# A change to a kernel

A Trainium2 kernel in Tile for eight cores. Each change is traced through the code before it is run; then its result is given, and at the end why.

## The inputs

From the reference program:

~~~python
kernel_name = 'mk_flamingo_gated_d1_seqx_r8_330a80'
~~~

The reference program's inputs, by name, type and shape, before any split over the cores:

~~~text
x: bfloat16 [8, 128, 128]
ctx_1024: bfloat16 [8, 128, 128]
g_xattn: bfloat16 [1]
g_ffn: bfloat16 [1]
L0_xattn_Wq: bfloat16 [128, 128]
L0_xattn_Wk: bfloat16 [128, 128]
L0_xattn_Wv: bfloat16 [128, 128]
L0_xattn_Wo: bfloat16 [128, 128]
L0_ffn_ln_gamma: bfloat16 [128]
L0_ffn_ln_beta: bfloat16 [128]
L0_ffn_router_w: bfloat16 [8, 128]
L0_ffn_gate_up_w: bfloat16 [8, 768, 128]
L0_ffn_down_w: bfloat16 [8, 128, 384]
L0_ffn_shared_gate_up_w: bfloat16 [256, 128]
L0_ffn_shared_down_w: bfloat16 [128, 128]
~~~

## The kernel

This version passes the check below.

~~~python
import concourse.bass as bass
import concourse.tile as tile
from concourse import mybir
from concourse.libnrt import (
    PhysicalAddress,
    get_dma_mask_from_physical,
    logical_to_physical_core_id,
)
F32 = mybir.dt.float32
F32R = mybir.dt.float32r
BF16 = mybir.dt.bfloat16
U32 = mybir.dt.uint32
ACT = mybir.ActivationFunctionType
ALU = mybir.AluOpType
AX = mybir.AxisListType
B = 8
S = 128
D = 128
E = 8
EPS = 1e-5
NEG = -1e9
SCALE = 8 ** -0.5
FOLD = float((1.0 + EPS) ** -0.5)
def input_shard_spec():
    return {
        "x": (("core_a", "core_b", "hbm"), None, None),
        "ctx_1024": (("core_a", "core_b", "hbm"), None, None),
    }
def kernel(tc: tile.TileContext, ins: dict, outs: list) -> None:
    nc = tc.nc
    out = outs[0]
    s, g, sp = nc.scalar, nc.gpsimd, nc.sync
    with tc.sbuf_pool(name="cst", bufs=1) as cst, tc.psum_pool(name="ps", bufs=1) as ps:
        def bank(tag, shape, dt, name):
            return ps.tile(shape, dt, name=name, tag=tag)
        def sb(shape, dt, name):
            return cst.tile(shape, dt, name=name)
        near = sb([96, 512], BF16, "near")
        far = sb([128, 512], BF16, "far")
        mine = sb([128, 128], BF16, "mine")
        with tc.manual_schedule():
            _compute(tc, ins, nc, bank, sb, mine)
        arrived = [tc.alloc_semaphore("arrived_near"), tc.alloc_semaphore("arrived_far")]
        gathered = [tc.alloc_semaphore("gathered_near"), tc.alloc_semaphore("gathered_far")]
        sent = tc.alloc_semaphore("sent")
        with tc.tile_critical(done={(gathered[0], 1): [near], (gathered[1], 1): [far, mine]}):
            for arm in g.switch_core_id(n=128):
                rank = arm.logical % 8
                root = PhysicalAddress.from_phys(
                    logical_to_physical_core_id(arm.logical - rank, arm.node_id_4), arm.pa.node_id)
                total = [0, 0]
                for r in range(1, 8):
                    src = PhysicalAddress.from_phys(
                        logical_to_physical_core_id(arm.logical - rank + r, arm.node_id_4), arm.pa.node_id)
                    m = get_dma_mask_from_physical(src.phys, root.phys)
                    half, slot = (0, near[32 * r - 32:32 * r, :]) if r < 4 else (1, far[32 * r - 128:32 * r - 96, :])
                    total[half] += 4 * m.bit_count()
                    if r == rank:
                        for a in range(4):
                            g.remote_dma(
                                slot[:, 128 * a:128 * a + 128], mine[32 * a:32 * a + 32, :],
                                remote_sem=arrived[half], local_sem=sent,
                                pid=root.pnc, routing_id=root.rid, dma_engine_mask=m)
                        g.memset(near[:].bitcast(F32), 0.0).then_inc(gathered[0], 1)
                        g.memset(far[:].bitcast(F32), 0.0).then_inc(gathered[1], 1)
                        g.wait_ge(sent, 4 * m.bit_count())
                if rank == 0:
                    g.wait_ge(arrived[0], total[0])
                    g.nop().then_inc(gathered[0], 1)
                    g.wait_ge(arrived[1], total[1])
                    g.nop().then_inc(gathered[1], 1)
        s.dma_start(out=out[0].rearrange("(p a) d -> a p d", a=4), in_=mine[:])
        sp.dma_start(out=out[1:4].rearrange("r (p a) d -> (r p) (a d)", a=4), in_=near[:])
        sp.dma_start(out=out[4:8].rearrange("r (p a) d -> (r p) (a d)", a=4), in_=far[:])
def _compute(tc, ins, nc, bank, sb, mine):
    v, s, g, pe, sp = nc.vector, nc.scalar, nc.gpsimd, nc.tensor, nc.sync
    x_sb = sb([128, 128], BF16, "x_sb")
    ctx_sb = sb([128, 128], BF16, "ctx_sb")
    wq = sb([128, 128], BF16, "wq")
    wk_ = sb([128, 128], BF16, "wk_")
    wv = sb([128, 128], BF16, "wv")
    wo = sb([128, 128], BF16, "wo")
    rw = sb([8, 128], BF16, "rw")
    vecs = sb([128, 4], BF16, "vecs")
    gb = sb([128, 128], BF16, "gb")
    brow = sb([1, 128], BF16, "brow")
    sp.dma_start(out=x_sb[:], in_=ins["x"][0])
    s.dma_start(out=ctx_sb[:], in_=ins["ctx_1024"][0])
    s.preload_act_table_set("natural_log_exp_and_others")
    s.dma_start(out=rw[:], in_=ins["L0_ffn_router_w"][:, :])
    sp.dma_start(out=wk_[:], in_=ins["L0_xattn_Wk"][:, :])
    sp.dma_start(out=wv[:], in_=ins["L0_xattn_Wv"][:, :])
    with nc.allow_non_contiguous_dma(reason="per-partition vectors"):
        sp.dma_start(out=vecs[:, 0:1], in_=ins["L0_ffn_ln_gamma"][:].unsqueeze(1))
    dif = sb([128, 128], F32, "dif")
    g.iota(dif[:], pattern=[[1, 128]], base=0, channel_multiplier=-1, allow_small_or_imprecise_dtypes=True)
    g.dma_start(out=wq[:], in_=ins["L0_xattn_Wq"][:, :])
    with nc.allow_non_contiguous_dma(reason="per-partition vectors"):
        g.dma_start(out=vecs[:, 2:3], in_=ins["g_xattn"][:].partition_broadcast(128))
        g.dma_start(out=vecs[:, 3:4], in_=ins["g_ffn"][:].partition_broadcast(128))
        g.dma_start(out=wo[:], in_=ins["L0_xattn_Wo"][:, :])
        g.dma_start(out=vecs[:, 1:2], in_=ins["L0_ffn_ln_beta"][:].unsqueeze(1))
        g.dma_start(out=gb[:], in_=ins["L0_ffn_ln_gamma"][:].partition_broadcast(128))
        g.dma_start(out=brow[:], in_=ins["L0_ffn_ln_beta"][:].unsqueeze(0))
    guT = sb([128, 1, 6144], BF16, "guT")
    sguT = sb([128, 1, 256], BF16, "sguT")
    dnT = sb([128, 3, 1024], BF16, "dnT")
    sdnT = sb([128, 1, 128], BF16, "sdnT")
    gu = ins["L0_ffn_gate_up_w"][:, :, :].rearrange("e f d -> (e f) d")
    dn = ins["L0_ffn_down_w"][:, :, :].rearrange("e d f -> (e d) f")
    for kind, i in (("h", 0), ("g", 0), ("d", 0), ("g", 1), ("g", 2), ("g", 3), ("s", 0), ("d", 1)):
        if kind == "g":
            sp.dma_start_transpose(out=guT[:, :, 1536 * i:1536 * i + 1536], in_=gu[1536 * i:1536 * i + 1536, :])
        elif kind == "d":
            sp.dma_start_transpose(out=dnT[:, :, 512 * i:512 * i + 512], in_=dn[512 * i:512 * i + 512, :])
        elif kind == "h":
            sp.dma_start_transpose(out=sguT[:], in_=ins["L0_ffn_shared_gate_up_w"][:, :])
        else:
            sp.dma_start_transpose(out=sdnT[:], in_=ins["L0_ffn_shared_down_w"][:, :])
    epst = sb([128, 1], F32, "epst")
    ident = sb([128, 128], BF16, "ident")
    neg_ident = sb([128, 128], BF16, "neg_ident")
    perm = sb([128, 128], BF16, "perm")
    mask_qk = sb([128, 128], BF16, "mask_qk")
    mask_kq = sb([128, 128], BF16, "mask_kq")
    sel = sb([128, 4], F32, "sel")
    vf = sb([128, 4, 4, 8], F32, "vf")
    vxp = sb([128, 2, 4, 160], BF16, "vxp")
    ones_e = sb([128, 4, 32], BF16, "ones_e")
    mean_c = sb([128, 1], BF16, "mean_c")
    ones_r = sb([1, 128], BF16, "ones_r")
    oner = sb([1, 128], F32, "oner")
    epsr = sb([1, 1], F32, "epsr")
    identr = sb([128, 128], F32R, "identr")
    gbf = sb([128, 128], F32, "gbf")
    xw = sb([128, 144], F32R, "xw")
    v.memset(epst[:], EPS)
    v.memset(mean_c[:], 1.0 / 128)
    v.memset(ones_r[:], 1.0)
    v.memset(oner[:], 1.0)
    v.memset(epsr[:], EPS * EPS / (1.0 + EPS))
    dif_p = dif[:].rearrange("k (p a) -> k a p", a=4)
    v.tensor_scalar(
        out=perm[:].rearrange("k (a p) -> k a p", a=4), in0=dif_p, scalar1=0.0, scalar2=None, op0=ALU.is_equal)
    v.tensor_scalar(out=mask_qk[:], in0=dif[:], scalar1=0.0, scalar2=NEG, op0=ALU.is_gt, op1=ALU.mult)
    v.tensor_scalar(out=ident[:], in0=dif[:], scalar1=0.0, scalar2=None, op0=ALU.is_equal)
    v.tensor_scalar(
        out=mask_kq[:].rearrange("k (a p) -> k a p", a=4), in0=dif_p, scalar1=0.0, scalar2=NEG,
        op0=ALU.is_lt, op1=ALU.mult)
    v.tensor_scalar(out=neg_ident[:], in0=ident[:], scalar1=-1.0, scalar2=None, op0=ALU.mult)
    v.tensor_scalar(out=xw[:, 0:128], in0=ident[:], scalar1=-1.0 / 128, scalar2=None, op0=ALU.add)
    v.tensor_reduce(
        out=sel[:].unsqueeze(2), in_=ident[:].rearrange("p (g j c) -> p j g c", g=4, j=4),
        axis=AX.XY, op=ALU.max)
    v.memset(ones_e[:], 0.0)
    for b in range(4):
        v.memset(ones_e[:, b, 8 * b:8 * b + 8], 1.0)
    v.memset(vxp[:, :, :, 0:128], 0.0)
    io = sb([128, 8], F32, "io")
    g.iota(io[:], pattern=[[1, 8]], base=0, channel_multiplier=0, allow_small_or_imprecise_dtypes=True)
    g.tensor_copy(out=identr[:], in_=ident[:])
    g.remote_dma_hostgen_rebase()
    sps = []
    for gi in range(4):
        t = bank(f"A{gi}", [128, 4, 128], F32, f"sps{gi}")
        pe.matmul(t[:], lhsT=perm[:], rhs=mask_qk[:].unsqueeze(1).to_broadcast([128, 4, 128]), start=True, stop=False)
        sps.append(t)
    stp = {}
    ST_BANK = {0: "B0", 1: "B2", 2: "B3", 3: "B1"}
    def st_bank(gi):
        stp[gi] = bank(ST_BANK[gi], [128, 4, 128], F32, f"stp{gi}")
    def st_mask(gi, j0=0, j1=4):
        pe.matmul(
            stp[gi][:, j0:j1, :], lhsT=ident[:],
            rhs=mask_kq[:].unsqueeze(1).to_broadcast([128, j1 - j0, 128]), start=j0 == 0, stop=False)
    def keep_warm(t, n):
        for _ in range(n):
            pe.matmul(t[:, 0, :], lhsT=ident[:], rhs=mask_qk[:], start=True, stop=True)
    pcw = bank("B0", [128, 2, 128], BF16, "pcw")
    pwq = bank("B1", [128, 128], BF16, "pwq")
    pxn = bank("B2", [128, 128], F32, "pxn")
    pk = bank("B3", [128, 4, 128], F32, "pk")
    st = sb([128, 6], F32, "st")
    mv = sb([128, 2], F32, "mv")
    rstd = sb([128, 1], F32, "rstd")
    xn = sb([128, 128], BF16, "xn")
    cT = sb([128, 2, 128], BF16, "cT")
    wqT = sb([128, 128], BF16, "wqT")
    wvT = sb([128, 128], BF16, "wvT")
    wo_p = sb([128, 128], F32R, "wo_p")
    ow = sb([128, 392], F32R, "ow")
    vecf = sb([128, 2], F32, "vecf")
    rwT = sb([128, 8], F32R, "rwT")
    rwTg = sb([128, 8], F32R, "rwTg")
    betb = sb([128, 128], F32R, "betb")
    xnT = sb([128, 128], BF16, "xnT")
    kx = sb([128, 4, 128], BF16, "kx")
    qT = sb([128, 128], BF16, "qT")
    tg = sb([128, 2], F32, "tg")
    v.bn_stats(out=st[:], in_=x_sb[:])
    v.bn_aggr(out=mv[:], in_=st[:])
    s.activation(out=rstd[:], in_=mv[:, 1:2], func=ACT.Ln, bias=epst[:])
    s.activation(out=rstd[:], in_=rstd[:], func=ACT.Exp, scale=-0.5)
    v.tensor_scalar(out=xn[:], in0=x_sb[:], scalar1=mv[:, 0:1], scalar2=rstd[:], op0=ALU.subtract, op1=ALU.mult)
    pe.transpose(pcw[:, 0, :], ctx_sb[:], ident[:])
    keep_warm(pk, 1)
    pe.transpose(pcw[:, 1, :], wk_[:], ident[:])
    s.copy(out=cT[:], in_=pcw[:])
    keep_warm(pk, 1)
    pe.transpose(pwq[:], wq[:], ident[:])
    s.copy(out=wqT[:], in_=pwq[:])
    keep_warm(pk, 2)
    prw = bank("B0", [128, 8], F32, "prw")
    pe.matmul(prw[:], lhsT=rw[:], rhs=ident[0:8, 0:8], start=True, stop=True)
    s.copy(out=rwT[:], in_=prw[:])
    pe.matmul(pxn[:], lhsT=xn[:], rhs=perm[:], start=True, stop=True)
    pe.matmul(pk[:, 0, :], lhsT=cT[:, 1, :], rhs=cT[:, 0, :], start=True, stop=True)
    s.copy(out=xnT[:], in_=pxn[:])
    v.tensor_tensor(
        out=kx[:],
        in0=pk[:, 0, :].unsqueeze(1).to_broadcast([128, 4, 128]),
        in1=sel[:].unsqueeze(2).to_broadcast([128, 4, 128]),
        op=ALU.mult,
    )
    pwv = bank("B1", [128, 128], BF16, "pwv")
    pe.transpose(pwv[:], wv[:], ident[:])
    s.copy(out=wvT[:], in_=pwv[:])
    st_bank(0)
    st_mask(0, 0, 3)
    pq = bank("B2", [128, 128], F32, "pq")
    pe.matmul(pq[:], lhsT=wqT[:], rhs=xnT[:], start=True, stop=True)
    st_mask(0, 3, 4)
    st_bank(3)
    st_mask(3, 0, 3)
    s.activation(out=tg[:], in_=vecs[:, 2:4], func=ACT.Exp, scale=2.0)
    s.copy(out=qT[:], in_=pq[:])
    v.tensor_scalar(out=tg[:], in0=tg[:], scalar1=1.0, scalar2=None, op0=ALU.add)
    v.reciprocal(out=tg[:], in_=tg[:])
    v.tensor_scalar(out=tg[:], in0=tg[:], scalar1=-2.0, scalar2=1.0, op0=ALU.mult, op1=ALU.add)
    v.tensor_scalar(
        out=wo_p[:].rearrange("p (j g c) -> p j g c", g=4, j=4),
        in0=wo[:].rearrange("p (g j c) -> p j g c", g=4, j=4), scalar1=tg[:, 0:1], scalar2=None, op0=ALU.mult)
    pv_ = bank("B3", [128, 128], F32, "pv_")
    pe.matmul(pv_[:], lhsT=cT[:, 0, :], rhs=wvT[:], start=True, stop=True)
    s.copy(out=vf[:], in_=pv_[:].rearrange("p (g j c) -> p j g c", g=4, j=4))
    vhi = vxp[:, 0].rearrange("p j (g c) -> p j g c", c=40)[:, :, :, 0:8]
    vlo = vxp[:, 1].rearrange("p j (g c) -> p j g c", c=40)[:, :, :, 0:8]
    g.tensor_copy(out=vecf[:], in_=vecs[:, 0:2])
    g.tensor_scalar(out=vecf[:, 0:1], in0=vecf[:, 0:1], scalar1=FOLD, scalar2=None, op0=ALU.mult)
    g.tensor_tensor(out=rwTg[:], in0=rwT[:], in1=vecf[:, 0:1].to_broadcast([128, 8]), op=ALU.mult)
    g.tensor_copy(out=betb[:], in_=vecf[:, 1:2].to_broadcast([128, 128]))
    g.tensor_copy(out=vhi, in_=vf[:])
    g.tensor_tensor(out=vlo, in0=vf[:], in1=vhi, op=ALU.subtract)
    mrow = sb([128, 16], BF16, "mrow")
    pT = sb([128, 16, 128], BF16, "pT")
    for gi in range(4):
        r = slice(32 * gi, 32 * gi + 32)
        pe.matmul(sps[gi][:], lhsT=qT[r, :], rhs=kx[r], start=False, stop=True, tile_position=(32 * gi, 0))
    st_mask(3, 3, 4)
    st_bank(1)
    st_mask(1)
    st_bank(2)
    st_mask(2)
    for j in range(4):
        for gi in range(4):
            r = slice(32 * gi, 32 * gi + 32)
            pe.matmul(
                stp[gi][:, j, :], lhsT=kx[r, j, :], rhs=qT[r, :], start=False, stop=False,
                tile_position=(32 * gi, 0))
    HALVES = {gi: [(0, 4)] for gi in range(4)}
    for gi in range(4):
        for j0, j1 in HALVES[gi]:
            v.tensor_reduce(
                out=mrow[:, 4 * gi + j0:4 * gi + j1], in_=sps[gi][:, j0:j1, :], axis=AX.X, op=ALU.max)
    def sub_max_pe(gi, j0=0, j1=4):
        for j in range(j0, j1):
            h = 4 * gi + j
            pe.matmul(
                stp[gi][:, j, :], lhsT=mrow[:, h:h + 1].to_broadcast([128, 128]), rhs=neg_ident[:],
                start=False, stop=j == 3)
    def sub_max_act(gi, j0=0, j1=4):
        s.activation(
            out=pT[:, 4 * gi + j0:4 * gi + j1, :], in_=stp[gi][:, j0:j1, :], func=ACT.Exp, scale=SCALE)
    def sub_max(gi):
        for half in HALVES[gi]:
            sub_max_pe(gi, *half)
            sub_max_act(gi, *half)
    den = bank("A1", [128, 128], F32, "den")
    num = bank("A2", [128, 128], F32, "num")
    acc = bank("A3", [128, 128], F32, "acc")
    def pv(gi):
        for part in range(3):
            for j in range(4):
                r = slice(32 * j, 32 * j + 32)
                p = pT[:, 4 * gi + j, :]
                if part == 0:
                    pe.matmul(
                        den[r, :], lhsT=ones_e[:, gi, :], rhs=p, start=gi == 0, stop=gi == 3,
                        tile_position=(0, 32 * j))
                else:
                    pe.matmul(
                        num[r, :], lhsT=vxp[:, part - 1, j, 32 * gi:32 * gi + 32], rhs=p,
                        start=gi == 0 and part == 1, stop=gi == 3 and part == 2, tile_position=(0, 32 * j))
    htg = sb([128, 2], F32, "htg")
    sub_max_pe(0)
    pwc = bank("A0", [128, 16], F32, "pwc")
    pe.matmul(pwc[:, 0:8], lhsT=xw[:, 0:128], rhs=rwTg[:], start=True, stop=True)
    pe.matmul(pwc[:, 8:16], lhsT=betb[:], rhs=rwT[:], start=True, stop=True)
    sub_max_act(0)
    s.copy(out=xw[:, 128:144], in_=pwc[:])
    g.tensor_scalar(out=htg[:], in0=tg[:, 1:2].to_broadcast([128, 2]), scalar1=0.5, scalar2=None, op0=ALU.mult)
    g.tensor_scalar(out=gbf[:], in0=gb[:], scalar1=FOLD, scalar2=None, op0=ALU.mult)
    sub_max(1)
    sub_max(2)
    pwo = bank("A0", [128, 392], F32, "pwo")
    pe.matmul(pwo[:, 0:136], lhsT=wo_p[:], rhs=xw[:, 0:136], start=True, stop=True)
    pe.matmul(pwo[:, 136:264], lhsT=x_sb[:], rhs=perm[:], start=True, stop=True)
    pe.matmul(pwo[:, 264:392], lhsT=wo_p[:], rhs=identr[:], start=True, stop=True)
    sub_max(3)
    pv(0)
    pv(1)
    pv(2)
    s.copy(out=ow[:, 0:264], in_=pwo[:, 0:264])
    warm = bank("B0", [128, 4, 128], F32, "warm")
    pv(3)
    x1T = bank("B2", [128, 128], F32, "x1T")
    x1 = bank("B1", [128, 136], F32, "x1")
    pe.matmul(acc[:], lhsT=perm[:], rhs=x_sb[:], start=True, stop=False)
    pe.matmul(x1T[:], lhsT=xw[:, 0:128], rhs=ow[:, 136:264], start=True, stop=False)
    pe.matmul(x1[:], lhsT=ow[:, 136:264], rhs=xw[:, 0:136], start=True, stop=False)
    keep_warm(warm, 5)
    oT = sb([128, 128], F32R, "oT")
    lden = sb([128, 128], F32, "lden")
    rden = sb([128, 128], F32, "rden")
    s.activation(out=lden[:], in_=den[:], func=ACT.Ln)
    s.activation(out=rden[:], in_=lden[:], func=ACT.Exp, scale=-1.0)
    v.tensor_tensor(out=oT[:], in0=num[:], in1=rden[:], op=ALU.mult)
    s.copy(out=ow[:, 264:392], in_=pwo[:, 264:392])
    sq = sb([128, 128], BF16, "sq")
    rs = sb([128, 1], F32, "rs")
    xg = sb([128, 128], BF16, "xg")
    drs = sb([128, 128], BF16, "drs")
    lg = sb([128, 8], F32, "lg")
    mx = sb([128, 8], F32, "mx")
    nT = sb([128, 128], BF16, "nT")
    sdnS = sb([128, 128], BF16, "sdnS")
    var = bank("A1", [128, 1], F32, "var")
    pn = bank("A2", [128, 128], F32, "pn")
    pe.matmul(var[:], lhsT=oner[:], rhs=epsr[:], start=True, stop=False)
    keep_warm(warm, 2)
    pe.matmul(x1T[:], lhsT=ow[:, 0:128], rhs=oT[:], start=False, stop=True)
    s.activation(out=sq[:], in_=x1T[:], func=ACT.Square)
    pe.matmul(x1[:], lhsT=oT[:], rhs=ow[:, 0:136], start=False, stop=True)
    v.tensor_tensor(out=xg[:], in0=x1[:, 0:128], in1=gbf[:], op=ALU.mult)
    pe.matmul(acc[:], lhsT=oT[:], rhs=ow[:, 264:392], start=False, stop=False)
    pe.matmul(pn[:], lhsT=brow[:], rhs=ones_r[:], start=True, stop=False)
    pe.matmul(var[:], lhsT=sq[:], rhs=mean_c[:], start=False, stop=True)
    s.activation(out=rs[:], in_=var[:], func=ACT.Ln)
    s.activation(out=rs[:], in_=rs[:], func=ACT.Exp, scale=-0.5)
    s.preload_act_table_set("silu_and_others")
    keep_warm(warm, 12)
    v.tensor_scalar(out=drs[:], in0=ident[:], scalar1=rs[:], scalar2=None, op0=ALU.mult)
    pe.matmul(pn[:], lhsT=xg[:], rhs=drs[:], start=False, stop=True)
    v.scalar_tensor_tensor(
        out=lg[:], in0=x1[:, 128:136], scalar=rs[:], in1=xw[:, 136:144], op0=ALU.mult, op1=ALU.add)
    v.max(out=mx[:], in_=lg[:])
    v.tensor_copy(out=nT[:], in_=pn[:])
    order = [(e, b) for e in range(6) for b in range(3)] + [(8, 0)] + [(e, b) for e in (6, 7) for b in range(3)]
    steps, at = [], 0
    for n in (2, 4, 4, 4, 4, 4, 3):
        steps.append(order[at:at + n])
        at += n
    last = {e: max(i for i, st_ in enumerate(steps) for x in st_ if x[0] == e) for e in range(9)}
    ypa = bank("A1", [128, 4, 128], F32, "ypa")
    ypb = bank("A2", [128, 4, 128], F32, "ypb")
    gps, ups, hs, sgs, ybf = {}, {}, {}, {}, {}
    dc = sb([128, 6, 128], BF16, "dc")
    comb = sb([128, 8], F32, "comb")
    def proj(i, half):
        if i >= len(steps):
            return
        n = len(steps[i])
        tag = ("B2", "B1", "A0")[i % 3] if half == 0 else ("B3", "B0", "B3", "B0", "B3", "B0", "B1")[i]
        t = bank(tag, [128, n, 128], F32, f"gu{half}_{i}")
        for k, (e, b) in enumerate(steps[i]):
            if e == 8:
                w = sguT[:, 0, 128 * half:128 * half + 128]
            else:
                c0 = e * 768 + half * 384 + b * 128
                w = guT[:, 0, c0:c0 + 128]
            pe.matmul(t[:, k, :], lhsT=w, rhs=nT[:], start=True, stop=True)
        (ups if half else gps)[i] = t
    def silu(i):
        if i >= len(steps):
            return
        sgs[i] = sb([128, len(steps[i]), 128], F32, f"sg{i}")
        s.activation(out=sgs[i][:], in_=gps[i][:], func=ACT.Silu)
    def hmul(i):
        hs[i] = sb([128, len(steps[i]), 128], BF16, f"h{i}")
        v.tensor_tensor(out=hs[i][:], in0=ups[i][:], in1=sgs[i][:], op=ALU.mult)
    yps = {}
    SLOT = {0: (0, 0), 1: (0, 1), 2: (1, 0), 3: (1, 1), 4: (0, 2), 5: (2, 0), 6: (1, 2), 7: (0, 3)}
    def yslot(e):
        b, k = SLOT[e]
        return (ypa, ypb, yps.get(5))[b][:, k, :]
    def down(i):
        for k, (e, b) in enumerate(steps[i]):
            if e == 8:
                pe.matmul(acc[:], lhsT=hs[i][:, k, :], rhs=sdnS[:], start=False, stop=False)
            else:
                pe.matmul(
                    yslot(e), lhsT=hs[i][:, k, :], rhs=dnT[:, b, e * 128:e * 128 + 128], start=b == 0, stop=b == 2)
    def yevac(e, n=2):
        b, k = SLOT[e]
        t = sb([128, n, 128], BF16, f"y{e}")
        s.copy(out=t[:], in_=(ypa, ypb, yps.get(5))[b][:, k:k + n, :])
        for i in range(n):
            ybf[e + i] = t[:, i, :]
    def accum(e, stop=False):
        pe.matmul(acc[:], lhsT=dc[:, e, :], rhs=ybf[e], start=False, stop=stop)
    proj(0, 0)
    proj(0, 1)
    proj(1, 0)
    proj(1, 1)
    ix = sb([128, 8], U32, "ix")
    nb = sb([128, 1], F32, "nb")
    th = sb([128, 8], F32, "th")
    dn_ = sb([128, 8], F32, "dn_")
    ex = sb([128, 8], F32, "ex")
    zs = sb([128, 1], F32, "zs")
    cc = sb([128, 1], F32, "cc")
    u = sb([128, 1], F32, "u")
    ixf = sb([128, 2], F32, "ixf")
    ca = sb([128, 8], F32, "ca")
    cb = sb([128, 8], F32, "cb")
    ms = sb([128, 8], F32, "ms")
    md = sb([128, 8], F32, "md")
    v.tensor_scalar(out=nb[:], in0=mx[:, 0:1], scalar1=-0.5, scalar2=None, op0=ALU.mult)
    v.max_index(out=ix[:], in_max=mx[:], in_values=lg[:])
    s.activation(out=th[:], in_=mx[:], func=ACT.Tanh, scale=0.5, bias=nb[:])
    silu(0)
    v.tensor_scalar(out=dn_[:], in0=th[:], scalar1=-1.0, scalar2=1.0, op0=ALU.mult, op1=ALU.add)
    v.reciprocal(out=dn_[:], in_=dn_[:])
    proj(2, 0)
    silu(1)
    g.tensor_copy(out=ixf[:], in_=ix[:, 0:2])
    g.tensor_scalar(out=ca[:], in0=io[:], scalar1=ixf[:, 0:1], scalar2=htg[:, 0:1], op0=ALU.is_equal, op1=ALU.mult)
    g.tensor_scalar(out=cb[:], in0=io[:], scalar1=ixf[:, 1:2], scalar2=htg[:, 0:1], op0=ALU.is_equal, op1=ALU.mult)
    g.tensor_tensor(out=ms[:], in0=ca[:], in1=cb[:], op=ALU.add)
    g.tensor_tensor(out=md[:], in0=ca[:], in1=cb[:], op=ALU.subtract)
    hmul(0)
    v.scalar_tensor_tensor(out=ex[:], in0=th[:], scalar=1.0, in1=dn_[:], op0=ALU.add, op1=ALU.mult, accum_out=zs[:])
    proj(3, 0)
    proj(2, 1)
    silu(2)
    hmul(1)
    down(0)
    proj(4, 0)
    silu(3)
    v.tensor_scalar(out=cc[:], in0=ex[:, 1:2], scalar1=-0.5, scalar2=0.5, op0=ALU.mult, op1=ALU.add)
    v.reciprocal(out=zs[:], in_=zs[:])
    proj(5, 0)
    proj(3, 1)
    down(1)
    hmul(2)
    s.activation(out=u[:], in_=cc[:], func=ACT.Tanh, scale=zs[:])
    silu(4)
    v.scalar_tensor_tensor(out=comb[:], in0=md[:], scalar=u[:], in1=ms[:], op0=ALU.mult, op1=ALU.add)
    g.tensor_tensor(out=sdnS[:], in0=sdnT[:, 0, :], in1=tg[:, 1:2].to_broadcast([128, 128]), op=ALU.mult)
    for e in range(0, 6, 2):
        g.tensor_tensor(
            out=dc[:, e:e + 2, :], in0=ident[:].unsqueeze(1).to_broadcast([128, 2, 128]),
            in1=comb[:, e:e + 2].unsqueeze(2).to_broadcast([128, 2, 128]), op=ALU.mult)
    hmul(3)
    yevac(0)
    proj(4, 1)
    down(2)
    silu(5)
    proj(6, 0)
    proj(5, 1)
    hmul(4)
    proj(6, 1)
    down(3)
    silu(6)
    hmul(5)
    yevac(2)
    yps[5] = bank("A0", [128, 1, 128], F32, "yp5")
    accum(0)
    accum(1)
    down(4)
    hmul(6)
    yevac(4, 1)
    yevac(5, 1)
    accum(2)
    accum(3)
    down(5)
    accum(4)
    accum(5, stop=True)
    prev = sb([128, 128], F32, "prev")
    part = sb([128, 128], F32, "part")
    s.copy(out=prev[:], in_=acc[:])
    down(6)
    v.scalar_tensor_tensor(out=part[:], in0=yslot(6), scalar=comb[:, 6:7], in1=prev[:], op0=ALU.mult, op1=ALU.add)
    v.scalar_tensor_tensor(out=mine[:], in0=yslot(7), scalar=comb[:, 7:8], in1=part[:], op0=ALU.mult, op1=ALU.add)
~~~

## The check

Each version is built for the chip and then run in the instruction-level simulator with its race detector on. The run must end, and the outputs must be finite and agree with the reference within bounds. A version can fail by a data race, a semaphore race, a deadlock, NaN or inf, wrong values, a read of memory that it has not written, or a refusal by the build. The simulator fills memory that was never written with NaN and refuses most reads of bytes that still belong to an earlier tile. Tile gives a tile its slot at its first write; tiles of one tag take their slots in the order in which the code first writes them, while other ready work may be reordered; a deadlock over slots is found when the kernel is built.

## Change 1, to the kernel above

~~~diff
--- before.py
+++ after.py
@@ -124,6 +124,7 @@
     mask_qk = sb([128, 128], BF16, "mask_qk")
     mask_kq = sb([128, 128], BF16, "mask_kq")
     sel = sb([128, 4], F32, "sel")
+    neg1 = sb([128, 1], F32, "neg1")
     vf = sb([128, 4, 4, 8], F32, "vf")
     vxp = sb([128, 2, 4, 160], BF16, "vxp")
     ones_e = sb([128, 4, 32], BF16, "ones_e")
@@ -137,6 +138,7 @@
     v.memset(epst[:], EPS)
     v.memset(mean_c[:], 1.0 / 128)
     v.memset(ones_r[:], 1.0)
+    v.memset(neg1[:], -1.0)
     v.memset(oner[:], 1.0)
     v.memset(epsr[:], EPS * EPS / (1.0 + EPS))
     dif_p = dif[:].rearrange("k (p a) -> k a p", a=4)
@@ -374,8 +376,10 @@
     ypa = bank("A1", [128, 4, 128], F32, "ypa")
     ypb = bank("A2", [128, 4, 128], F32, "ypb")
     gps, ups, hs, sgs, ybf = {}, {}, {}, {}, {}
-    dc = sb([128, 6, 128], BF16, "dc")
-    comb = sb([128, 8], F32, "comb")
+    comb = sb([128, 6], F32, "comb")
+    comw = sb([128, 2], BF16, "comw")
+    cbb = sb([128, 2, 128], BF16, "cbb")
+    nTw = sb([128, 2, 128], BF16, "nTw")
     def proj(i, half):
         if i >= len(steps):
             return
@@ -388,7 +392,8 @@
             else:
                 c0 = e * 768 + half * 384 + b * 128
                 w = guT[:, 0, c0:c0 + 128]
-            pe.matmul(t[:, k, :], lhsT=w, rhs=nT[:], start=True, stop=True)
+            rhs = nTw[:, e - 6, :] if half and e in (6, 7) else nT[:]
+            pe.matmul(t[:, k, :], lhsT=w, rhs=rhs, start=True, stop=True)
         (ups if half else gps)[i] = t
     def silu(i):
         if i >= len(steps):
@@ -399,25 +404,24 @@
         hs[i] = sb([128, len(steps[i]), 128], BF16, f"h{i}")
         v.tensor_tensor(out=hs[i][:], in0=ups[i][:], in1=sgs[i][:], op=ALU.mult)
     yps = {}
-    SLOT = {0: (0, 0), 1: (0, 1), 2: (1, 0), 3: (1, 1), 4: (0, 2), 5: (2, 0), 6: (1, 2), 7: (0, 3)}
+    SLOT = {0: (0, 0), 1: (0, 1), 2: (1, 0), 3: (1, 1), 4: (0, 2), 5: (2, 0)}
     def yslot(e):
         b, k = SLOT[e]
         return (ypa, ypb, yps.get(5))[b][:, k, :]
-    def down(i):
+    def down(i, stop=False):
+        n = len(steps[i])
         for k, (e, b) in enumerate(steps[i]):
-            if e == 8:
-                pe.matmul(acc[:], lhsT=hs[i][:, k, :], rhs=sdnS[:], start=False, stop=False)
+            if e >= 6:
+                w = sdnS[:] if e == 8 else dnT[:, b, e * 128:e * 128 + 128]
+                pe.matmul(acc[:], lhsT=hs[i][:, k, :], rhs=w, start=False, stop=stop and k == n - 1)
             else:
                 pe.matmul(
                     yslot(e), lhsT=hs[i][:, k, :], rhs=dnT[:, b, e * 128:e * 128 + 128], start=b == 0, stop=b == 2)
-    def yevac(e, n=2):
-        b, k = SLOT[e]
-        t = sb([128, n, 128], BF16, f"y{e}")
-        s.copy(out=t[:], in_=(ypa, ypb, yps.get(5))[b][:, k:k + n, :])
-        for i in range(n):
-            ybf[e + i] = t[:, i, :]
-    def accum(e, stop=False):
-        pe.matmul(acc[:], lhsT=dc[:, e, :], rhs=ybf[e], start=False, stop=stop)
+    def yevac(e):
+        ybf[e] = sb([128, 128], BF16, f"y{e}")
+        s.activation(out=ybf[e][:], in_=yslot(e), func=ACT.Copy, scale=comb[:, e:e + 1])
+    def accum(e):
+        pe.matmul(acc[:], lhsT=ident[:], rhs=ybf[e][:], start=False, stop=False)
     proj(0, 0)
     proj(0, 1)
     proj(1, 0)
@@ -428,7 +432,8 @@
     dn_ = sb([128, 8], F32, "dn_")
     ex = sb([128, 8], F32, "ex")
     zs = sb([128, 1], F32, "zs")
-    cc = sb([128, 1], F32, "cc")
+    w = sb([128, 1], F32, "w")
+    rz = sb([128, 1], F32, "rz")
     u = sb([128, 1], F32, "u")
     ixf = sb([128, 2], F32, "ixf")
     ca = sb([128, 8], F32, "ca")
@@ -450,32 +455,36 @@
     g.tensor_tensor(out=md[:], in0=ca[:], in1=cb[:], op=ALU.subtract)
     hmul(0)
     v.scalar_tensor_tensor(out=ex[:], in0=th[:], scalar=1.0, in1=dn_[:], op0=ALU.add, op1=ALU.mult, accum_out=zs[:])
+    g.tensor_tensor(out=rz[:], in0=zs[:], in1=neg1[:], op=ALU.pow)
+    g.tensor_scalar(out=w[:], in0=ex[:, 1:2], scalar1=-0.5, scalar2=0.5, op0=ALU.mult, op1=ALU.add)
     proj(3, 0)
     proj(2, 1)
     silu(2)
     hmul(1)
     down(0)
     proj(4, 0)
+    s.activation(out=u[:], in_=w[:], func=ACT.Tanh, scale=rz[:])
     silu(3)
-    v.tensor_scalar(out=cc[:], in0=ex[:, 1:2], scalar1=-0.5, scalar2=0.5, op0=ALU.mult, op1=ALU.add)
-    v.reciprocal(out=zs[:], in_=zs[:])
+    v.scalar_tensor_tensor(
+        out=comw[:], in0=md[:, 6:8], scalar=u[:], in1=ms[:, 6:8], op0=ALU.mult, op1=ALU.add)
     proj(5, 0)
+    pcb = bank("B2", [128, 2, 128], F32, "pcb")
+    for e in range(2):
+        pe.matmul(pcb[:, e, :], lhsT=comw[:, e:e + 1].to_broadcast([128, 128]), rhs=ident[:], start=True, stop=True)
     proj(3, 1)
     down(1)
+    s.copy(out=cbb[:], in_=pcb[:])
+    g.tensor_tensor(out=sdnS[:], in0=sdnT[:, 0, :], in1=tg[:, 1:2].to_broadcast([128, 128]), op=ALU.mult)
+    g.tensor_tensor(out=nTw[:], in0=nT[:].unsqueeze(1).to_broadcast([128, 2, 128]), in1=cbb[:], op=ALU.mult)
+    g.scalar_tensor_tensor(out=comb[:], in0=md[:, 0:6], scalar=u[:], in1=ms[:, 0:6], op0=ALU.mult, op1=ALU.add)
     hmul(2)
-    s.activation(out=u[:], in_=cc[:], func=ACT.Tanh, scale=zs[:])
     silu(4)
-    v.scalar_tensor_tensor(out=comb[:], in0=md[:], scalar=u[:], in1=ms[:], op0=ALU.mult, op1=ALU.add)
-    g.tensor_tensor(out=sdnS[:], in0=sdnT[:, 0, :], in1=tg[:, 1:2].to_broadcast([128, 128]), op=ALU.mult)
-    for e in range(0, 6, 2):
-        g.tensor_tensor(
-            out=dc[:, e:e + 2, :], in0=ident[:].unsqueeze(1).to_broadcast([128, 2, 128]),
-            in1=comb[:, e:e + 2].unsqueeze(2).to_broadcast([128, 2, 128]), op=ALU.mult)
     hmul(3)
-    yevac(0)
     proj(4, 1)
     down(2)
     silu(5)
+    yevac(0)
+    yevac(1)
     proj(6, 0)
     proj(5, 1)
     hmul(4)
@@ -484,21 +493,18 @@
     silu(6)
     hmul(5)
     yevac(2)
+    yevac(3)
     yps[5] = bank("A0", [128, 1, 128], F32, "yp5")
     accum(0)
     accum(1)
     down(4)
     hmul(6)
-    yevac(4, 1)
-    yevac(5, 1)
+    yevac(4)
+    yevac(5)
     accum(2)
     accum(3)
     down(5)
     accum(4)
-    accum(5, stop=True)
-    prev = sb([128, 128], F32, "prev")
-    part = sb([128, 128], F32, "part")
-    s.copy(out=prev[:], in_=acc[:])
-    down(6)
-    v.scalar_tensor_tensor(out=part[:], in0=yslot(6), scalar=comb[:, 6:7], in1=prev[:], op0=ALU.mult, op1=ALU.add)
-    v.scalar_tensor_tensor(out=mine[:], in0=yslot(7), scalar=comb[:, 7:8], in1=part[:], op0=ALU.mult, op1=ALU.add)
+    accum(5)
+    down(6, stop=True)
+    s.copy(out=mine[:], in_=acc[:])
~~~

### Trace

1. Hunks in order.
 - `neg1` [128,1] F32 is added, with a VectorE memset to -1.0.
 - `dc` is removed. `comb` shrinks to [128,6]. `comw` [128,2] BF16, `cbb` and `nTw` [128,2,128] BF16 appear.
 - `proj` uses `nTw[:, e - 6, :]` as moving operand for half 1 of experts 6 and 7.
 - `SLOT` loses 6 and 7. `down` sends e >= 6 into `acc` (tag A3) and gains `stop`. `yevac` handles one expert and scales by `comb`. `accum` uses `ident`.
 - `cc` becomes `w`, and `rz` is new. GpSimd computes both, `rz` by `pow`. The `u` Tanh moves up.
 - `comw` comes from VectorE. `pcb` takes tag B2 and is copied to `cbb`. GpSimd makes `sdnS`, `nTw` and `comb`.
 - The tail drops `prev` and `part`. `s.copy(out=mine[:], in_=acc[:])` ends the kernel's compute.

2. Which experts sit in which step? `order` has 18 + 1 + 6 = 25 entries, and the sizes 2,4,4,4,4,4,3 add to 25. Step 0 is (0,0),(0,1). Step 1 is (0,2),(1,0..2). Step 2 is (2,0..2),(3,0). Step 3 is (3,1),(3,2),(4,0),(4,1). Step 4 is (4,2),(5,0..2). Step 5 is (8,0),(6,0..2). Step 6 is (7,0..2). Only `proj(5,1)` and `proj(6,1)` read `nTw`, and expert 8 keeps `nT[:]`.

3. Is the algebra the same? `pcb[m,n]` is the sum over k of `comw[k,e]` times `ident[k,n]`, which is `comw[n,e]` on every partition. `nTw` is therefore `nT` with token n scaled by its weight. The up projection is linear, `hmul` multiplies it by the unscaled silu, and the down projection is linear, so expert 6 or 7 enters `acc` already weighted. `nT` columns come from `rhs=drs[:]`, diagonal in the partition order of `lg`, so the weight order matches. Index `e - 6` matches columns `md[:, 6:8]`. Experts 0 to 5 receive `comb[:, e:e + 1]` as a per-partition scale, tokens being the partitions of `yslot(e)`, and `ident` adds them unchanged. The sum is the former one.

4. Does `u` keep its value? `w` = 0.5 - 0.5*ex[1], as `cc` was. `rz` = zs^-1, where `zs` sums (1+th)/(1-th) with th in (-1, 0] and th = 0 at the maximum. So `zs` is at least about 1 and the power is finite. `neg1` is written in full by `v.memset(neg1[:], -1.0)` long before. The in-place reciprocal on `zs` is gone, so nothing rewrites it under the GpSimd read.

5. Tag B2 gets an extra tenant. Its writing order is `gu0_0`, `gu0_3`, `pcb`, `gu0_6`. `pcb` needs `silu(3)` to have read `gu0_3`, and `silu(3)` precedes the `cbb` copy on ScalarE. `gu0_6` needs that copy, and `proj(6, 0)` stands after it. `pcb` takes 2*128*4 = 1024 bytes, inside one 2 KiB bank. B1 holds `gu0_1`, `gu0_4`, `gu1_6`, and `proj(6, 1)` follows `silu(4)`.

6. Can the new chain close a cycle? ScalarE runs silu(2), `u`, silu(3), the `cbb` copy, silu(4). `u` waits on GpSimd `rz` and `w`, which wait on `ex` and `zs` from VectorE, placed after `hmul(0)`. `hmul(0)` needs only `proj(0,1)` and `silu(0)`. VectorE then does `hmul(1)`, `comw` (needs `u`, `md`, `ms`), `hmul(2)`. TensorE runs `proj(5,0)`, which needs A0 freed by `silu(2)`, and then `pcb`, which needs `comw` and `silu(3)`. None of these wait on a TensorE instruction behind `pcb`. `proj(3,1)` uses B0, freed by `hmul(1)`; `proj(4,1)` uses B3, freed by `hmul(2)`, whose inputs come from `proj(2,1)`, ahead of `pcb`. The graph is acyclic.

7. GpSimd order is `rz`, `w`, `sdnS`, `nTw`, `comb`. `nTw` waits for `cbb`, and `comb` comes before its first reader `yevac(0)`, which stands after `silu(5)`. Does `silu(5)` or an earlier ScalarE item need `comb`? No, it reads `gps[5]`, made from `nT` alone. `nTw` is written before `proj(5, 1)` in code order. The lanes read only their own partitions, so the Trainium skill's caution about another Q7 core's partitions does not bite.

8. Are the new operands legal? GpSimd touches `zs`, `neg1`, `ex`, `nT`, `cbb`, `md`, `ms`, `u`, all in SBUF; `pcb` is read out by ScalarE, respecting the rule that GpSimd has no PSUM access. The Copy activation takes a [128,1] pointer scale, which the skill's ScalarE page lists as an operand form. A broadcast [128,1] BF16 stationary operand is the same form as `mrow[:, h:h + 1].to_broadcast([128, 128])`. The skill does not say whether GpSimd accepts `pow` in `tensor_tensor` or runs `scalar_tensor_tensor`. That is the residual build question, and no printed line refuses it.

9. PSUM groups. In `ypa`, experts 0, 1 and 4 accumulate one after another, so a `start` clearing the bank's bits never meets an open group; `ypb` holds 2 and 3 likewise. `acc` began with `start=True` on `lhsT=perm[:]`, has bank A3 to itself, and every later matmul has `start=False`. Its sequence ends accum 0,1,2,3, `down(5)`, accum 4,5, `down(6, stop=True)`, with stop at k = 2 of n = 3. The copy to `mine` reads after that.

10. Is `yevac` early anywhere? `yevac(0)` and `yevac(1)` follow `down(1)`, which finishes both. `yevac(2)` and `yevac(3)` follow `down(3)`, and (3,2) is in step 3. `yevac(4)` and `yevac(5)` follow `down(4)`. `yp5` takes A0 after `silu(5)` has read `gu0_5`. `accum(0)` follows the evacuation of 0. Each `ybf[e]` is a separate named tile written in full.

11. Names: `w` inside `proj` and `down` is assigned there, hence local; the outer `w` tile is not captured. `comb[:, 6:7]`, `dc`, `prev`, `part` and `cc` have no remaining reader. `yslot` is called only for e < 6. SBUF shrinks on balance: `dc`, `prev` and `part` outweigh the additions.

12. `mine` now has a ScalarE writer in place of VectorE; it is still one full [128,128] write before the critical section, which names `mine` and sends it. Rounding: `comw` and the scaled `ybf` are BF16, where the old `dc` and `ybf` were BF16 as well, so the error stays of the same size.

13. Weighing: no race, cycle, unwritten read or wrong sum emerged. The riskiest new access is `pcb` in B2 between `gu0_3` and `gu0_6`, closed by `s.copy(out=cbb[:], in_=pcb[:])` standing before `proj(6, 0)`. The remaining doubt is the build accepting the two new GpSimd forms. The forecast is that the version should pass.

Verdict before the run: it passes the check (chance of passing: 79 in 100).

### Result

The version was refused by the build.

~~~text
ValueError: I-536: Engine Pool is invalid for TensorScalarPtr instruction. Must be DVE. A scalar_tensor_tensor runs only on the Vector engine (DVE), and the compiler refuses the program. Use nc.vector.scalar_tensor_tensor
~~~

## Trying a fix

The build says that a `scalar_tensor_tensor` on Pool is invalid: the TensorScalarPtr instruction must run on DVE. I-536 is the message's name for the refused instruction. One printed line issues that form from GpSimd, `g.scalar_tensor_tensor(out=comb[:], in0=md[:, 0:6], scalar=u[:], ...)`. Change 1 set it off by moving `comb` from VectorE. Step 8 left this form as a doubt but did not find it refused. The other uses, for `lg`, `ex` and `comw`, are already on VectorE. A repair has to compute md*u + ms for columns 0 to 5 in a form that its engine takes. VectorE does so in one instruction at the same place: `comw` has already waited there for the same `u`, `md` and `ms`, so no intermediate tile is needed.

~~~diff
--- before.py
+++ after.py
@@ -477,5 +477,5 @@
     g.tensor_tensor(out=sdnS[:], in0=sdnT[:, 0, :], in1=tg[:, 1:2].to_broadcast([128, 128]), op=ALU.mult)
     g.tensor_tensor(out=nTw[:], in0=nT[:].unsqueeze(1).to_broadcast([128, 2, 128]), in1=cbb[:], op=ALU.mult)
-    g.scalar_tensor_tensor(out=comb[:], in0=md[:, 0:6], scalar=u[:], in1=ms[:, 0:6], op0=ALU.mult, op1=ALU.add)
+    v.scalar_tensor_tensor(out=comb[:], in0=md[:, 0:6], scalar=u[:], in1=ms[:, 0:6], op0=ALU.mult, op1=ALU.add)
     hmul(2)
     silu(4)
~~~

VectorE takes the instruction, as it does for `comw`. It now runs `comw`, `comb`, `hmul(2)`; `comb` waits for nothing that `comw` did not, so no cycle appears, and `yevac(0)` still follows its writer. No tile or byte of space is added. The remaining risk is a second refusal that the first one hid, chiefly `ALU.pow` in the GpSimd `tensor_tensor`; the dataflow otherwise holds, so a pass is likelier than not. Chance of passing: 80 in 100.

The patched version passed the check.

The run confirms that VectorE accepts the moved line and that nothing else in change 1 is refused or fails the check; the patched version was not run on a chip. The patch cures the fault for the check. It gives up one part of the change, GpSimd as the engine of `comb`, and puts one more VectorE instruction ahead of `hmul(2)`. No other place needs the same repair.

## Why change 1 failed

The rule that decides the case is that a `scalar_tensor_tensor` runs only on the Vector engine. It comes from the build's message. Before the change the `comb` formula was legal because it was issued as `v.scalar_tensor_tensor(out=comb[:], in0=md[:], ...)`, as was each other instruction of that form. Operands in SBUF did not make the moved line legal on GpSimd.

On a chip. The build refuses this version, so no program exists and nothing reaches a chip.

The trace in hindsight. Step 8 went wrong. It checked that the operands lie in SBUF, left open whether GpSimd runs the two new forms, and closed on "no printed line refuses it". Silence was taken as permission. The printed code gave a warning: before the change, every `scalar_tensor_tensor` is called on `v`, while the compute work on `g` is `tensor_tensor`, `tensor_scalar`, `tensor_copy`, `iota` and `memset`. A form moved to an engine on which it never appeared needed a firm source. Step 13 kept this doubt but ranked `pcb` as the riskiest access.

The other half of the doubt, `g.tensor_tensor(out=rz[:], ..., op=ALU.pow)`, is unchanged in the patched version, so the build accepts it. Step 2's 25 entries and step 5's 1024 bytes recount correctly. Step 12 compared roundings with `dc` and `ybf` only. Experts 6 and 7 were weighted before by F32 columns of `comb`, so the BF16 `comw` is a new rounding for them, which played no part in the refusal.

To carry over. When a change moves an instruction to another engine, check that the engine runs that instruction form at all, besides where its operands lie. On GpSimd a `scalar_tensor_tensor` is refused by the build, while the same line on VectorE was accepted here.
